# A change to a kernel

A Trainium2 kernel in Tile for eight cores. Each change is traced through the code before it is run; then its result is given, and at the end why.

## The inputs

From the reference program:

~~~python
kernel_name = 'mk_vit_tower_d1_tok_img768_r4_cad461'
~~~

The reference program's inputs, by name, type and shape, before any split over the cores:

~~~text
x: bfloat16 [64, 3, 96, 96]
L0_tok_ln1_g: bfloat16 [768]
L0_tok_ln1_b: bfloat16 [768]
L0_tok_W_lin: bfloat16 [768, 192]
L0_tok_b_lin: bfloat16 [192]
L0_tok_ln2_g: bfloat16 [192]
L0_tok_ln2_b: bfloat16 [192]
L0_tok_pos_embedding: bfloat16 [1, 37, 192]
L0_tok_cls_token: bfloat16 [1, 1, 192]
L0_attn_Wq: bfloat16 [192, 512]
L0_attn_Wk: bfloat16 [192, 512]
L0_attn_Wv: bfloat16 [192, 768]
L0_attn_Wrk: bfloat16 [32, 512]
L0_attn_r_w_bias: bfloat16 [8, 64]
L0_attn_r_r_bias: bfloat16 [8, 64]
L0_attn_Wo: bfloat16 [768, 192]
L0_attn_bo: bfloat16 [192]
L0_ffn_Wg: bfloat16 [192, 8]
L0_ffn_W1: bfloat16 [8, 192, 768]
L0_ffn_b1: bfloat16 [8, 768]
L0_ffn_W2: bfloat16 [8, 768, 192]
L0_ffn_b2: bfloat16 [8, 192]
~~~

## The kernel

This version passes the check below.

~~~python
import numpy as np
import concourse.bass as bass
from concourse import mybir
f32 = mybir.dt.float32
bf16 = mybir.dt.bfloat16
u32 = mybir.dt.uint32
Act = mybir.ActivationFunctionType
Alu = mybir.AluOpType
AX = mybir.AxisListType
NB, T, D = 8, 37, 192
NT = NB * T
GRP = [(0, 3), (3, 3), (6, 2)]
CAP = int(1.25 * 64 * T * 2 / 8)
NREL = 2 * T - 1
def input_shard_spec():
    return {"x": (("core_a", "core_b", "hbm"), None, None, None)}
def _consts():
    import ml_dtypes
    n37 = np.arange(111) % T
    cb = np.zeros((128, 128 + 4 * 111 + NREL), np.float32)
    cb[:, :128] = np.eye(128)
    o = 128
    cb[n37, o + np.arange(111)] = 1.0
    cb[37, o:o + 111] = (n37 == 0)
    cb[38, o:o + 111] = (n37 != 0)
    o += 111
    cb[40, o:o + 111] = (n37 != 0)
    o += 111
    cb[39, o:o + 111] = 1.0
    o += 111
    cb[41, o:o + 111] = 1.0
    o += 111
    pos = np.arange(-T + 1, T, dtype=np.float32)
    pr = np.exp(np.log(T + 1) / 16).astype(np.float32)
    cw = pr ** np.arange(1, 17, dtype=np.float32) - np.float32(1.0)
    emb = (cw[None] > np.abs(pos)[:, None]).astype(np.float32)
    pe = np.concatenate([emb, np.sign(pos)[:, None] * emb], -1)
    cb[:32, o:o + NREL] = pe.T
    dl = np.zeros((8, 8), np.float32)
    for p in range(8):
        dl[p, :p] = 2.0 ** -25
        dl[p, p] = -4.0
    return cb.astype(ml_dtypes.bfloat16), dl
def kernel(tc, ins, outs):
    nc = tc.nc
    out = outs[0]
    x = ins["x"]
    cb_np, dl_np = _consts()
    cb_d = nc.inline_tensor(cb_np, name="cb_const")
    dl_d = nc.inline_tensor(dl_np, name="dl_const")
    RP = 8 * NREL
    rd = nc.dram_tensor("rel_scratch", [4, 128, RP], bf16)
    nc.scalar.preload_act_table_set("natural_log_exp_and_others")
    from contextlib import ExitStack
    with ExitStack() as es:
        cp = es.enter_context(tc.sbuf_pool(name="cp", bufs=1))
        wk = es.enter_context(tc.sbuf_pool(name="wk", bufs=2))
        sm = es.enter_context(tc.sbuf_pool(name="sm", bufs=3))
        pp_cm = tc.psum_pool(name="pp", bufs=8)
        pp = pp_cm.__enter__()
        pa_cm = tc.sbuf_pool(name="pa", bufs=1)
        pa = pa_cm.__enter__()
        def persist(shape, dt, name):
            return cp.tile(shape, dt, name=name)
        def mmt(shape, name, dt=f32):
            return pp.tile(shape, dt, name=name, tag="mm", bufs=8)
        XN = [pa.tile([48, 1536], bf16, name=f"xn{c}") for c in range(3)]
        XW = [pa.tile([48, 6, 256], bf16, name=f"xw{c}") for c in range(3)]
        Wf = pa.tile([128, 2, 3, D], bf16, name="wlin")
        Gl = persist([128, 2, 3], bf16, "ln1g")
        Bl = persist([128, 2, 3], bf16, "ln1b")
        cb = persist([128, 128 + 4 * 111 + NREL], bf16, "cb")
        ROWS = persist([42, D], bf16, "rows")
        Wq = persist([96, 2, 512], bf16, "wq")
        Wk = persist([96, 2, 512], bf16, "wk_")
        Wv = persist([96, 2, 768], bf16, "wv")
        Wo = persist([96, 8, D], bf16, "wo")
        Wrk = persist([32, 512], bf16, "wrk")
        rb = persist([128, 2, 4], bf16, "rb")
        Wg = persist([96, 2, 8], bf16, "wg")
        b2 = persist([8, D], bf16, "b2")
        delta = persist([128, 8], f32, "delta")
        W1 = persist([97, 8, 2, 768], bf16, "w1")
        W2 = [persist([128, 2, 3, 2, D], bf16, f"w2_{e}") for e in range(4)]
        def xload(c, eng):
            base = x[0:1]
            eng.dma_start(out=XN[c][:], in_=bass.AP(base.tensor, base.offset + c * 9216, [[27648, NB], [1536, 6], [1, 1536]]))
        xload(0, nc.sync)
        nc.scalar.dma_start(out=cb[:], in_=cb_d[:, :])
        xload(1, nc.sync)
        nc.scalar.dma_start(out=Wf[:].rearrange("p h c n -> p h (c n)"), in_=ins["L0_tok_W_lin"][:, :].rearrange("(h p c) n -> p h (c n)", h=2, c=3))
        nc.gpsimd.dma_start(out=Gl[:], in_=ins["L0_tok_ln1_g"][:].rearrange("(h p c) -> p h c", h=2, c=3))
        nc.gpsimd.dma_start(out=Bl[:], in_=ins["L0_tok_ln1_b"][:].rearrange("(h p c) -> p h c", h=2, c=3))
        xload(2, nc.sync)
        nc.scalar.dma_start(out=ROWS[0:37], in_=ins["L0_tok_pos_embedding"][0, 0:T])
        nc.scalar.dma_start(out=Wrk[:], in_=ins["L0_attn_Wrk"][:, :])
        nc.sync.dma_start(out=Wq[:], in_=ins["L0_attn_Wq"][:].rearrange("(k p) n -> p k n", p=96))
        nc.gpsimd.dma_start(out=ROWS[37:38], in_=ins["L0_tok_cls_token"][0])
        for i, key in ((38, "L0_tok_ln2_b"), (39, "L0_attn_bo"), (40, "L0_tok_ln2_g"), (41, "L0_tok_b_lin")):
            nc.gpsimd.dma_start(out=ROWS[i:i + 1], in_=ins[key][:].unsqueeze(0))
        nc.sync.dma_start(out=Wk[:], in_=ins["L0_attn_Wk"][:].rearrange("(k p) n -> p k n", p=96))
        nc.sync.dma_start(out=Wv[:], in_=ins["L0_attn_Wv"][:].rearrange("(k p) n -> p k n", p=96))
        nc.sync.dma_start(out=Wo[:], in_=ins["L0_attn_Wo"][:].rearrange("(h p) n -> p h n", p=96))
        nc.gpsimd.dma_start(out=rb[:, 0], in_=ins["L0_attn_r_w_bias"][:].rearrange("(a c) k -> (c k) a", c=2))
        nc.gpsimd.dma_start(out=rb[:, 1], in_=ins["L0_attn_r_r_bias"][:].rearrange("(a c) k -> (c k) a", c=2))
        nc.gpsimd.dma_start(out=Wg[:], in_=ins["L0_ffn_Wg"][:].rearrange("(k p) n -> p k n", p=96))
        nc.gpsimd.dma_start(out=b2[:], in_=ins["L0_ffn_b2"][:, :])
        pid = nc.gpsimd.partition_id()
        nc.gpsimd.dma_start(out=delta[:], in_=dl_d[bass.ds(pid, 1), :].broadcast_to([128, 8]))
        for e in range(4):
            nc.gpsimd.dma_start(out=W1[0:96, 2 * e:2 * e + 2].rearrange("p e k n -> p (e k) n"), in_=ins["L0_ffn_W1"][2 * e:2 * e + 2].rearrange("e (k p) n -> p (e k) n", p=96))
        nc.gpsimd.dma_start(out=W1[96:97, :, 0], in_=ins["L0_ffn_b1"][:, :].unsqueeze(0))
        identb = cb[:, 0:128]
        sel = [cb[0:42, 128 + 111 * i:128 + 111 * (i + 1)] for i in range(4)]
        peb = cb[0:32, 128 + 444:128 + 444 + NREL]
        ones = persist([128, 128], bf16, "ones")
        nc.vector.memset(ones[:], 1.0)
        epst = persist([128, 1], f32, "epst")
        nc.vector.memset(epst[:], 1e-5)
        XT = pa.tile([128, 6, NB, T], bf16, name="xtok")
        X2 = pa.tile([128, 6, NB, T], bf16, name="xsq")
        hnT = [persist([96, 2, nb, 64], bf16, f"hnT{g}") for g, (b0, nb) in enumerate(GRP)]
        Q2 = [persist([128, 4, nb, 64], bf16, f"q2{g}") for g, (b0, nb) in enumerate(GRP)]
        KZ = [persist([128, 4, nb, 2, T], bf16, f"kz{g}") for g, (b0, nb) in enumerate(GRP)]
        rkZ = persist([128, 4, 2, NREL], bf16, "rkz")
        RK = [persist([128, 8, T], bf16, f"rk{j}") for j in range(4)]
        PP = [persist([128, 8, 64], bf16, f"pp{j}") for j in range(4)]
        PL = persist([128, 3, 9], f32, "pl")
        xT = persist([97, 2, NT], bf16, "xT")
        GW = pa.tile([128, 6, D + 1], bf16, name="gw")
        nc.vector.memset(XT[:, :, :, 0:1], 0.0)
        nc.vector.memset(X2[:, :, :, 0:1], 0.0)
        pwarm = mmt([128, 128], "warm")
        for i in range(24):
            nc.tensor.matmul(pwarm[:], lhsT=ones[:], rhs=ones[:], start=True, stop=True)
        nc.vector.memset(GW[:, :, D:D + 1], 1.0)
        nc.vector.memset(rkZ[:], 0.0)
        for g in range(3):
            nc.vector.memset(hnT[g][:, :, :, T:64], 0.0)
            nc.vector.memset(Q2[g][:, :, :, T:64], 0.0)
        for g in range(3):
            nc.vector.memset(KZ[g][0:64, :, :, 1, :], 0.0)
            nc.vector.memset(KZ[g][64:128, :, :, 0, :], 0.0)
        for j in range(4):
            nc.gpsimd.memset(RK[j][32:64], 0.0)
            nc.gpsimd.memset(RK[j][96:128], 0.0)
            nc.gpsimd.memset(PP[j][:, :, T:64], 0.0)
        nc.gpsimd.memset(PL[:], 0.0)
        nc.gpsimd.memset(xT[96:97], 1.0)
        identf = persist([128, 128], f32, "identf")
        nc.gpsimd.tensor_copy(identf[:], identb)
        rbf = persist([128, 2, 4], f32, "rbf")
        nc.gpsimd.tensor_copy(rbf[:], rb[:])
        dB = persist([128, 4], bf16, "dB")
        nc.gpsimd.tensor_tensor(out=dB[:], in0=rb[:, 0], in1=rb[:, 1], op=Alu.subtract)
        WgF = persist([96, 2, 8], f32, "wgf")
        nc.gpsimd.tensor_copy(WgF[:], Wg[:])
        b2f = persist([8, D], f32, "b2f")
        nc.gpsimd.tensor_copy(b2f[:], b2[:])
        iota = persist([128, NT], f32, "iota")
        nc.gpsimd.iota(iota[:], pattern=[[1, NT]], base=0, channel_multiplier=0, allow_small_or_imprecise_dtypes=True)
        tri = [persist([128, NT], bf16, f"tri{g}") for g in range(3)]
        for g in range(3):
            nc.gpsimd.memset(tri[g][:], 1.0)
            nc.gpsimd.affine_select(out=tri[g][:], in_=tri[g][:], pattern=[[1, NT]], compare_op=Alu.is_gt, fill=0.0, base=-111 * g, channel_multiplier=-1)
        Glf = persist([128, 2, 3], f32, "glf")
        nc.vector.tensor_copy(Glf[:], Gl[:])
        for c in range(3):
            pt = mmt([128, 12, 48], "ps_xt", bf16)
            xw = XW[c][:].rearrange("p w (a q) -> p w a q", q=16)
            xs = XN[c][:].rearrange("p (a w q) -> p w a q", w=6, q=16)
            nc.vector.tensor_copy(xw[:, 0:4], xs[:, 0:4])
            nc.scalar.copy(xw[:, 4:6], xs[:, 4:6])
            for hh in range(2):
                for w in range(6):
                    nc.tensor.transpose(pt[:, hh * 6 + w, :], XW[c][:, w, hh * 128:hh * 128 + 128], identb[:48, :48])
            for hh in range(2):
                dst = XT[:, 2 * c + hh, :, 1:T].rearrange("p b (h w) -> p b h w", w=6)
                src = pt[:, hh * 6:hh * 6 + 6, :].rearrange("p w (b h) -> p b h w", h=6)
                if hh == 0:
                    nc.vector.tensor_copy(dst, src)
                else:
                    nc.scalar.copy(dst, src)
            nc.vector.tensor_tensor(out=X2[:, 2 * c, :, 1:T], in0=XT[:, 2 * c, :, 1:T], in1=XT[:, 2 * c, :, 1:T], op=Alu.mult)
            nc.scalar.activation(X2[:, 2 * c + 1, :, 1:T], XT[:, 2 * c + 1, :, 1:T], Act.Square)
        for c in range(3):
            nc.vector.tensor_scalar(out=GW[:, 2 * c, 0:D], in0=Wf[:, 0, c], scalar1=Glf[:, 0, c:c + 1], scalar2=None, op0=Alu.mult)
            nc.scalar.activation(GW[:, 2 * c + 1, 0:D], Wf[:, 1, c], Act.Copy, scale=Glf[:, 1, c:c + 1])
        def rstd_of(var_ap, n, tag):
            l = sm.tile([128, 1], f32, name=f"ln_{tag}")
            nc.scalar.activation(l[:n], var_ap, Act.Ln, bias=epst[:n])
            yield
            r = sm.tile([128, 1], f32, name=f"rs_{tag}")
            ei = nc.scalar.activation(r[:n], l[:n], Act.Exp, scale=-0.5)
            if tag == "l4":
                e1s.append(ei)
            return r
        def lnstats(src, n, tag):
            st = sm.tile([128, 6], f32, name=f"bs_{tag}")
            nc.vector.bn_stats(out=st[:n], in_=src)
            mv = sm.tile([128, 2], f32, name=f"mv_{tag}")
            yield
            nc.vector.bn_aggr(out=mv[:n], in_=st[:n])
            yield
            r = yield from rstd_of(mv[:n, 1:2], n, tag)
            return mv, r
        h = [persist([111, D], f32, f"h{g}") for g in range(3)]
        hb = [persist([111, D], f32, f"hb{g}") for g in range(3)]
        h2 = [persist([111, D], f32, f"h2{g}") for g in range(3)]
        V = [persist([128, 384], bf16, f"v{b}") for b in range(NB)]
        OT = [persist([96, 8, nb * T], bf16, f"ot{g}") for g, (b0, nb) in enumerate(GRP)]
        RS = [persist([128, 8, NREL], bf16, f"rs{j}") for j in range(4)]
        gate = [persist([111, 8], f32, f"gate{g}") for g in range(3)]
        s_bc = persist([111, D], f32, "s_bc")
        c_bc = persist([111, D], f32, "c_bc")
        PB = persist([111, D], f32, "pb")
        g2 = persist([111, D], f32, "g2")
        bo = persist([111, D], f32, "bo")
        def img(b):
            return (0, b) if b < 3 else (1, b - 3) if b < 6 else (2, b - 6)
        e1s, tanhs = [], []
        def after(a, b):
            tc.add_manual_dep(a.ins, b.ins.name, mybir.DependencyInfo(mybir.DependencyClass.NoSync, mybir.DependencyReason.DATA), reason="order")
        def drive(gens):
            gens = list(gens)
            while gens:
                nxt = []
                for gen in gens:
                    try:
                        next(gen)
                        nxt.append(gen)
                    except StopIteration:
                        pass
                gens = nxt
        def delayed(gen, k):
            for _ in range(k):
                yield
            yield from gen
        def tables():
            ps = mmt([128, 4, NREL], "ps_rk")
            for m in range(4):
                nc.tensor.matmul(ps[:, m], lhsT=Wrk[:, m * 128:(m + 1) * 128], rhs=peb, start=True, stop=True)
            for c in range(2):
                nc.vector.tensor_copy(rkZ[c * 64:c * 64 + 64, :, c, :], ps[c * 64:c * 64 + 64])
        def rows_s():
            ps = mmt([111, D], "ps_s")
            for j in range(6):
                nc.tensor.matmul(ps[:], lhsT=ones[:, 0:111], rhs=GW[:, j, 0:D], start=(j == 0), stop=(j == 5))
            nc.scalar.copy(s_bc[:], ps[:])
            ps = mmt([111, D], "ps_c")
            nc.tensor.matmul(ps[:], lhsT=sel[3], rhs=ROWS[:], start=True, stop=False)
            for j in range(6):
                nc.tensor.matmul(ps[:], lhsT=Bl[:, j % 2, j // 2:j // 2 + 1].broadcast_to([128, 111]), rhs=Wf[:, j % 2, j // 2], start=False, stop=(j == 5))
            nc.scalar.copy(c_bc[:], ps[:])
        def rows_b():
            for i, dst in enumerate((PB, g2, bo)):
                ps = mmt([111, D], "ps_row")
                nc.tensor.matmul(ps[:], lhsT=sel[i], rhs=ROWS[:], start=True, stop=True)
                nc.scalar.copy(dst[:], ps[:])
        def tok(g):
            b0, nb = GRP[g]
            n = nb * T
            ps = mmt([111, D + 4], "ps_tok")
            for j in range(6):
                nc.tensor.matmul(ps[:n, 0:D + 1], lhsT=XT[:, j, b0:b0 + nb].rearrange("p b t -> p (b t)"), rhs=GW[:, j], start=(j == 0), stop=(j == 5))
            for j in range(6):
                nc.tensor.matmul(ps[:n, D + 2:D + 3], lhsT=X2[:, j, b0:b0 + nb].rearrange("p b t -> p (b t)"), rhs=ones[:, 0:1], start=(j == 0), stop=(j == 5))
            if g == 0:
                rows_s()
                rows_b()
            yield
            mu = sm.tile([128, 1], f32, name="mu1")
            nc.vector.tensor_scalar(out=mu[:n], in0=ps[:n, D:D + 1], scalar1=1.0 / 768, scalar2=None, op0=Alu.mult)
            yield
            mq = sm.tile([128, 1], f32, name="mq1")
            nc.vector.tensor_tensor(out=mq[:n], in0=mu[:n], in1=mu[:n], op=Alu.mult)
            yield
            vr = sm.tile([128, 1], f32, name="vr1")
            nc.vector.scalar_tensor_tensor(out=vr[:n], in0=ps[:n, D + 2:D + 3], scalar=1.0 / 768, in1=mq[:n], op0=Alu.mult, op1=Alu.subtract)
            yield
            rs = yield from rstd_of(vr[:n], n, "l1")
            yield
            nm = sm.tile([128, 1], f32, name="nm1")
            nc.vector.scalar_tensor_tensor(out=nm[:n], in0=mu[:n], scalar=-1.0, in1=rs[:n], op0=Alu.mult, op1=Alu.mult)
            yield
            t1 = wk.tile([111, D], f32, name="t1", bufs=3)
            nc.vector.scalar_tensor_tensor(out=t1[:n], in0=s_bc[:n], scalar=nm[:n], in1=c_bc[:n], op0=Alu.mult, op1=Alu.add)
            yield
            y = wk.tile([111, D], f32, name="y", bufs=3)
            nc.vector.scalar_tensor_tensor(out=y[:n], in0=ps[:n, 0:D], scalar=rs[:n], in1=t1[:n], op0=Alu.mult, op1=Alu.add)
            yield
            mv, rs = yield from lnstats(y[:n], n, "l2")
            yn = wk.tile([111, D], f32, name="yn")
            nc.vector.scalar_tensor_tensor(out=yn[:n], in0=y[:n], scalar=mv[:n, 0:1], in1=g2[:n], op0=Alu.subtract, op1=Alu.mult)
            yield
            nc.vector.scalar_tensor_tensor(out=h[g][:n], in0=yn[:n], scalar=rs[:n], in1=PB[:n], op0=Alu.mult, op1=Alu.add)
            nc.gpsimd.tensor_tensor(out=hb[g][:n], in0=h[g][:n], in1=bo[:n], op=Alu.add)
            yield
            mv, rs = yield from lnstats(h[g][:n], n, "l3")
            hn = wk.tile([111, D], bf16, name="hn")
            nc.vector.tensor_scalar(out=hn[:n], in0=h[g][:n], scalar1=mv[:n, 0:1], scalar2=rs[:n], op0=Alu.subtract, op1=Alu.mult)
            yield
            pt = mmt([96, 2, 128], "ps_hT", bf16)
            for k in range(2):
                nc.tensor.transpose(pt[:, k, 0:n], hn[:n, k * 96:(k + 1) * 96], identb[:n, :n])
            nc.scalar.copy(hnT[g][:, :, :, 0:T], pt[:, :, 0:n].rearrange("p k (b t) -> p k b t", t=T))
        def q_(g):
            b0, nb = GRP[g]
            n = nb * T
            ps = mmt([128, 4, n], "ps_q")
            for m in range(4):
                for k in range(2):
                    nc.tensor.matmul(ps[:, m], lhsT=Wq[:, k, m * 128:(m + 1) * 128], rhs=hnT[g][:, k, :, 0:T], start=(k == 0), stop=(k == 1))
            nc.vector.scalar_tensor_tensor(out=Q2[g][:, :, :, 0:T].rearrange("p m b t -> p (m b) t"), in0=ps[:].rearrange("p m (b t) -> p (m b) t", t=T), scalar=0.125, in1=rbf[:, 1, :].unsqueeze(2).broadcast_to([128, 4, n]), op0=Alu.mult, op1=Alu.add)
        def k_(g):
            b0, nb = GRP[g]
            n = nb * T
            ps = mmt([128, 4, n], "ps_k")
            for m in range(4):
                for k in range(2):
                    nc.tensor.matmul(ps[:, m], lhsT=Wk[:, k, m * 128:(m + 1) * 128], rhs=hnT[g][:, k, :, 0:T], start=(k == 0), stop=(k == 1))
            nc.scalar.copy(KZ[g][0:64, :, :, 0, :].rearrange("p m b t -> p (m b) t"), ps[0:64].rearrange("p m (b t) -> p (m b) t", t=T))
            nc.vector.tensor_copy(KZ[g][64:128, :, :, 1, :].rearrange("p m b t -> p (m b) t"), ps[64:128].rearrange("p m (b t) -> p (m b) t", t=T))
        def v_(g):
            b0, nb = GRP[g]
            for b in range(b0, b0 + nb):
                ps = mmt([128, 4, 96], "ps_v")
                for k in range(2):
                    for c in range(2):
                        wv = Wv[:, k, :].rearrange("p (a c v) -> p c a v", c=2, v=96)[:, c]
                        nc.tensor.matmul(ps[64 * c:64 * c + 64], lhsT=hnT[g][:, k, b - b0, :], rhs=wv, start=(k == 0), stop=(k == 1))
                if b % 3 == 2:
                    nc.vector.tensor_copy(V[b][:], ps[:].rearrange("p a v -> p (a v)"))
                else:
                    nc.scalar.copy(V[b][:], ps[:].rearrange("p a v -> p (a v)"))
        def rel(j):
            for u in range(2):
                ps = mmt([128, 2, 2, NREL], "ps_r")
                for i in range(2):
                    g, bi = img(2 * j + i)
                    for mm in range(2):
                        m = u * 2 + mm
                        nc.tensor.matmul(ps[64 * i:64 * i + 64, mm], lhsT=Q2[g][:, m, bi, :], rhs=rkZ[:, m], start=True, stop=True)
                dst = RS[j][:, 4 * u:4 * u + 4, :].rearrange("p h r -> p (h r)")
                srcp = ps[:].rearrange("p a b r -> p (a b r)")
                if u == 0:
                    nc.scalar.copy(dst, srcp)
                else:
                    nc.vector.tensor_copy(dst, srcp)
            nc.sync.dma_start(out=rd[j], in_=RS[j][:].rearrange("p h r -> p (h r)"))
        def rel_back(j):
            for i in range(2):
                base = rd[j]
                sk = bass.AP(base.tensor, base.offset + 64 * i * RP + T - 1, [[RP - 1, T], [NREL, 8], [1, T]])
                last = nc.sync.dma_start(out=RK[j][64 * i:64 * i + T], in_=sk)
            return last
        def attn(j):
            S = mmt([128, 8, T], "S")
            for i in range(2):
                r = slice(64 * i, 64 * i + 64)
                g, bi = img(2 * j + i)
                for m in range(4):
                    o = S[r, 2 * m:2 * m + 2, :]
                    nc.tensor.matmul(o, lhsT=Q2[g][:, m, bi, :], rhs=KZ[g][:, m, bi], start=(m == 0), stop=False, skip_group_check=True)
                    nc.tensor.matmul(o, lhsT=dB[:, m:m + 1].broadcast_to([128, 64]), rhs=KZ[g][:, m, bi], start=False, stop=False, skip_group_check=True)
                nc.tensor.matmul(S[r], lhsT=identb[:, r], rhs=RK[j][:], start=False, stop=True, skip_group_check=True)
            yield
            mx = sm.tile([128, 8], f32, name="mx")
            nc.vector.tensor_reduce(out=mx[:], in_=S[:], axis=AX.X, op=Alu.max)
            yield
            sd = wk.tile([128, 8, T], f32, name="sd")
            nc.vector.tensor_tensor(out=sd[:], in0=S[:], in1=mx[:].unsqueeze(2).broadcast_to([128, 8, T]), op=Alu.subtract)
            ex = wk.tile([128, 8, T], f32, name="ex")
            nc.scalar.activation(ex[:], sd[:], Act.Exp)
            yield
            su = sm.tile([128, 8], f32, name="su")
            nc.vector.tensor_reduce(out=su[:], in_=ex[:], axis=AX.X, op=Alu.add)
            ri = sm.tile([128, 8], f32, name="ri")
            nc.vector.reciprocal(ri[:], su[:])
            nc.gpsimd.tensor_tensor(out=PP[j][:, :, 0:T], in0=ex[:], in1=ri[:].unsqueeze(2).broadcast_to([128, 8, T]), op=Alu.mult)
            yield
            yield
            pt = mmt([128, 4, 128], "ptp", bf16)
            for m in range(4):
                nc.tensor.transpose(pt[:, m], PP[j][:, 2 * m:2 * m + 2, :].rearrange("p a s -> p (a s)"), identb)
            PT = wk.tile([128, 8, T], bf16, name="PT")
            nc.scalar.copy(PT[:], pt[:].rearrange("p m (i t) -> p (m i) t", i=2)[:, :, 0:T])
            yield
            for c in range(2):
                po = mmt([96, 4, 2, T], f"po{c}")
                for m in range(4):
                    for i in range(2):
                        nc.tensor.matmul(po[:, m, i], lhsT=V[2 * j + i][64 * c:64 * c + T, m * 96:(m + 1) * 96], rhs=PT[64 * c:64 * c + T, 2 * m + i, :], start=True, stop=True)
                def evac(dst, src):
                    if c == 0:
                        nc.vector.tensor_copy(dst, src)
                    else:
                        nc.scalar.copy(dst, src)
                if j == 1:
                    for i in range(2):
                        g, bi = img(2 + i)
                        evac(OT[g][:, c::2, bi * T:(bi + 1) * T], po[:, :, i])
                else:
                    g, bi = img(2 * j)
                    evac(OT[g][:, c::2, bi * T:(bi + 2) * T], po[:].rearrange("p m i t -> p m (i t)"))
        def wo(g):
            b0, nb = GRP[g]
            n = nb * T
            tsl = slice(b0 * T, b0 * T + n)
            ps = mmt([111, D], "ps_wo")
            for hh in range(8):
                nc.tensor.matmul(ps[:n], lhsT=OT[g][:, hh, :], rhs=Wo[:, hh], start=(hh == 0), stop=(hh == 7))
            yield
            nc.vector.tensor_tensor(out=h2[g][:n], in0=ps[:n], in1=hb[g][:n], op=Alu.add)
            yield
            mv, rs = yield from lnstats(h2[g][:n], n, "l4")
            xf = wk.tile([111, D], f32, name="xf")
            nc.vector.tensor_scalar(out=xf[:n], in0=h2[g][:n], scalar1=mv[:n, 0:1], scalar2=rs[:n], op0=Alu.subtract, op1=Alu.mult)
            yield
            pt = mmt([96, 2, 128], "ps_xT")
            for k in range(2):
                nc.tensor.transpose(pt[:, k, 0:n], xf[:n, k * 96:(k + 1) * 96], identf[:n, :n])
            xTf = wk.tile([96, 2, 111], f32, name="xTf")
            nc.vector.tensor_copy(xTf[:, :, 0:n], pt[:, :, 0:n])
            nc.scalar.copy(xT[0:96, :, tsl], pt[:, :, 0:n])
            yield
            pg = mmt([111, 8], "ps_g")
            for k in range(2):
                nc.tensor.matmul(pg[:n], lhsT=xTf[:, k, 0:n], rhs=WgF[:, k], start=(k == 0), stop=(k == 1))
            yield
            lg = sm.tile([128, 8], f32, name="lg")
            nc.vector.tensor_copy(lg[:n], pg[:n])
            yield
            m8 = sm.tile([128, 8], f32, name="m8")
            nc.vector.max(out=m8[:n], in_=lg[:n])
            yield
            df = sm.tile([128, 1], f32, name="df")
            nc.vector.tensor_tensor(out=df[:n], in0=m8[:n, 1:2], in1=m8[:n, 0:1], op=Alu.subtract)
            th = sm.tile([128, 1], f32, name="th")
            tanhs.append(nc.scalar.activation(th[:n], df[:n], Act.Tanh, scale=0.5))
            i8 = sm.tile([128, 8], u32, name="i8")
            nc.vector.max_index(out=i8[:n], in_max=m8[:n], in_values=lg[:n])
            yield
            i8f = sm.tile([128, 2], f32, name="i8f")
            nc.vector.tensor_copy(i8f[:n], i8[:n, 0:2])
            yield
            o1 = sm.tile([128, 8], f32, name="o1")
            nc.vector.tensor_scalar(out=o1[:n], in0=iota[:n, 0:8], scalar1=i8f[:n, 0:1], scalar2=None, op0=Alu.is_equal)
            w0 = sm.tile([128, 1], f32, name="w0")
            nc.vector.tensor_scalar(out=w0[:n], in0=th[:n], scalar1=-0.5, scalar2=0.5, op0=Alu.mult, op1=Alu.add)
            o2 = sm.tile([128, 8], f32, name="o2")
            nc.vector.tensor_scalar(out=o2[:n], in0=iota[:n, 0:8], scalar1=i8f[:n, 1:2], scalar2=None, op0=Alu.is_equal)
            yield
            nc.vector.tensor_scalar(out=PL[:n, g, 8:9], in0=w0[:n], scalar1=0.75, scalar2=None, op0=Alu.subtract)
            nc.vector.tensor_tensor(out=PL[:n, g, 0:8], in0=o1[:n], in1=o2[:n], op=Alu.add)
            post.append((g, n, w0, th, o1, o2))
        def gates():
            for g, n, w0, th, o1, o2 in post:
                w1 = sm.tile([128, 1], f32, name="w1")
                nc.gpsimd.tensor_scalar(out=w1[:n], in0=th[:n], scalar1=0.5, scalar2=0.5, op0=Alu.mult, op1=Alu.add)
                gt = sm.tile([128, 8], f32, name="gt")
                nc.gpsimd.tensor_scalar(out=gt[:n], in0=o1[:n], scalar1=w0[:n], scalar2=None, op0=Alu.mult)
                g2t = sm.tile([128, 8], f32, name="g2t")
                nc.gpsimd.tensor_scalar(out=g2t[:n], in0=o2[:n], scalar1=w1[:n], scalar2=None, op0=Alu.mult)
                nc.gpsimd.tensor_tensor(out=gate[g][:n], in0=g2t[:n], in1=gt[:n], op=Alu.add)
        post = []
        drive([delayed(tok(0), 0), delayed(tok(1), 2), delayed(tok(2), 4)])
        pa_cm.__exit__(None, None, None)
        pb = es.enter_context(tc.sbuf_pool(name="pb", bufs=1, reuse_waits="tile"))
        tables()
        q_(0)
        q_(1)
        rel(0)
        k_(0)
        q_(2)
        rel(1)
        rel(2)
        v_(0)
        rel(3)
        for j in range(4):
            last = rel_back(j)
        for e in range(4):
            dw = nc.sync.dma_start(out=W2[e][:].rearrange("p e k r n -> p (e k) (r n)"), in_=ins["L0_ffn_W2"][2 * e:2 * e + 2].rearrange("e (k p r) n -> p (e k) (r n)", p=128, r=2))
            after(dw, last)
        k_(1)
        v_(1)
        k_(2)
        v_(2)
        drive([delayed(attn(j), j) for j in range(4)])
        drive([delayed(wo(g), g) for g in range(3)])
        pp_cm.__exit__(None, None, None)
        G = persist([128, 8, 27], f32, "G")
        grp8 = [list(range(8))]
        with tc.collective(replica_groups=grp8, shared_outs=[G[:]], sems=1) as cc:
            (recv,) = cc.sems
            cc.remote_dma_broadcast_einops(G[:], PL[:].rearrange("p a b -> p (a b)"), remote_sem=recv, repeat="R p f -> S p R f")
            cc.wait_inc(recv, 16, acquire=[G[:]])
        pre = nc.scalar.preload_act_table_set("gelu_and_others")
        for i_ in e1s:
            after(pre, i_)
        for i_ in tanhs:
            after(i_, pre)
        gates()
        pq_cm = tc.psum_pool(name="pq", bufs=1, reuse_waits="tile")
        pq = pq_cm.__enter__()
        Hs = [pb.tile([128, 6, NT], bf16, name=f"hs{e}") for e in range(8)]
        def up(e, c0, c1):
            for q in range(3):
                ph = pq.tile([128, 2, 512], f32, name="ph", tag="ph", bufs=3)
                for r in range(2):
                    cs = slice(q * 256 + r, q * 256 + 256, 2)
                    nc.tensor.matmul(ph[:, r, c0:c1], lhsT=W1[:, e, 0, cs], rhs=xT[:, 0, c0:c1], start=True, stop=False)
                    nc.tensor.matmul(ph[:, r, c0:c1], lhsT=W1[0:96, e, 1, cs], rhs=xT[0:96, 1, c0:c1], start=False, stop=True)
                after(nc.scalar.activation(Hs[e][:, 2 * q:2 * q + 2, c0:c1], ph[:, :, c0:c1], Act.Gelu), pre)
        acc = [persist([111, D], f32, f"acc{g}") for g in range(3)]
        OB = [persist([nb * T, D], bf16, f"ob{g}") for g, (b0, nb) in enumerate(GRP)]
        OUTR = [pb.tile([nb * T, 8, D], bf16, name=f"outr{g}") for g, (b0, nb) in enumerate(GRP)]
        for e in range(3):
            up(e, 0, 222)
        for e in range(3):
            up(e, 222, NT)
        pw = pq.tile([128, NT], f32, name="pw", tag="pr", bufs=1)
        for g, (b0, nb) in enumerate(GRP):
            n = nb * T
            nc.tensor.transpose(pw[:, b0 * T:b0 * T + n], PL[:n, g, 8:9].broadcast_to([n, 128]), identf[:n, :n])
        OW = persist([128, NT], f32, "OW")
        nc.vector.tensor_copy(OW[:], pw[:])
        C = [pb.tile([128, NT], bf16, name=f"C{q}") for q in range(27)]
        Mb = persist([128, 27, 8], bf16, "Mb")
        nc.vector.tensor_copy(Mb[:, 24:27], PL[:, :, 0:8])
        for g in range(3):
            c1 = wk.tile([128, NT], f32, name="c1")
            nc.vector.scalar_tensor_tensor(out=c1[:], in0=OW[:], scalar=PL[:, g, 8:9], in1=tri[g][:], op0=Alu.is_equal, op1=Alu.mult)
            nc.vector.scalar_tensor_tensor(out=C[24 + g][:], in0=OW[:], scalar=PL[:, g, 8:9], in1=c1[:], op0=Alu.is_lt, op1=Alu.add)
        Gv = G[:].rearrange("p r (a b) -> p r a b", b=9)
        nc.vector.tensor_copy(Mb[:, 0:24].rearrange("p (r a) e -> p r a e", a=3), Gv[:, :, :, 0:8])
        Ga = persist([128, 8, 3], f32, "Ga")
        nc.vector.tensor_tensor(out=Ga[:], in0=Gv[:, :, :, 8], in1=delta[:].unsqueeze(2).broadcast_to([128, 8, 3]), op=Alu.add)
        for q in range(24):
            nc.vector.tensor_scalar(out=C[q][:], in0=OW[:], scalar1=Ga[:, q // 3, q % 3:q % 3 + 1], scalar2=None, op0=Alu.is_lt)
        for e in range(3, 7):
            up(e, 0, NT)
        pr = pq.tile([8, NT], f32, name="pr", tag="pr2", bufs=1)
        for i, q in enumerate([24, 25, 26] + list(range(24))):
            nc.tensor.matmul(pr[:], lhsT=Mb[:, q], rhs=C[q][:], start=(i == 0), stop=(i == 26))
        kT = persist([8, NT], f32, "kT")
        nc.vector.tensor_scalar(out=kT[:], in0=pr[:], scalar1=float(CAP), scalar2=None, op0=Alu.is_lt)
        up(7, 0, NT)
        pq_cm.__exit__(None, None, None)
        pz = es.enter_context(tc.psum_pool(name="pz", bufs=8, reuse_waits="tile"))
        def pzt(shape, name):
            return pz.tile(shape, f32, name=name, tag="z", bufs=8)
        of = out[:].rearrange("(r b) t d -> r (b t) d", r=8)
        def keep(g):
            b0, nb = GRP[g]
            n = nb * T
            ts = slice(b0 * T, b0 * T + n)
            pk = pzt([111, 8], "pk")
            nc.tensor.transpose(pk[:n], kT[:, ts], identf[:8, :8])
            nc.vector.tensor_tensor(out=gate[g][:n], in0=gate[g][:n], in1=pk[:n], op=Alu.mult)
            yield
            pk = pzt([8, 128], "pk2")
            nc.tensor.transpose(pk[:, :n], gate[g][:n], identf[:n, :n])
            gT = sm.tile([8, 128], f32, name="gT")
            nc.vector.tensor_copy(gT[:, :n], pk[:, :n])
            yield
            pk = pzt([111, D], "pk3")
            nc.tensor.matmul(pk[:n], lhsT=gT[:, :n], rhs=b2f[:], start=True, stop=True)
            nc.vector.tensor_tensor(out=acc[g][:n], in0=h2[g][:n], in1=pk[:n], op=Alu.add)
        def down(g):
            b0, nb = GRP[g]
            n = nb * T
            ts = slice(b0 * T, b0 * T + n)
            for e in range(8):
                py = pzt([111, D], "py")
                for m in range(6):
                    nc.tensor.matmul(py[:n], lhsT=Hs[e][:, m, ts], rhs=W2[e // 2][:, e % 2, m // 2, m % 2], start=(m == 0), stop=(m == 5))
                if g == 0 and e == 0:
                    drive([keep(0), keep(1), keep(2)])
                dst = OB[g][:] if e == 7 else acc[g][:n]
                nc.vector.scalar_tensor_tensor(out=dst, in0=py[:n], scalar=gate[g][:n, e:e + 1], in1=acc[g][:n], op0=Alu.mult, op1=Alu.add)
            with tc.collective(replica_groups=grp8, shared_outs=[OUTR[g][:]], sems=1) as cc:
                (recv,) = cc.sems
                cc.remote_dma_broadcast_einops(OUTR[g][:], OB[g][:], remote_sem=recv, repeat="R p f -> S p R f")
                cc.wait_inc(recv, 16, acquire=[OUTR[g][:]])
            nc.sync.dma_start(out=of[:, ts].rearrange("r p d -> p r d"), in_=OUTR[g][:])
        for g in range(3):
            down(g)
~~~

## The check

Each version is built for the chip and then run in the instruction-level simulator with its race detector on. The run must end, and the outputs must be finite and agree with the reference within bounds. A version can fail by a data race, a semaphore race, a deadlock, NaN or inf, wrong values, a read of memory that it has not written, or a refusal by the build. The simulator fills memory that was never written with NaN and refuses most reads of bytes that still belong to an earlier tile. Tile gives a tile its slot at its first write; tiles of one tag take their slots in the order in which the code first writes them, while other ready work may be reordered; a deadlock over slots is found when the kernel is built.

## Change 1, to the kernel above

~~~diff
--- before.py
+++ after.py
@@ -93,18 +93,18 @@
         nc.gpsimd.dma_start(out=Bl[:], in_=ins["L0_tok_ln1_b"][:].rearrange("(h p c) -> p h c", h=2, c=3))
         xload(2, nc.sync)
         nc.scalar.dma_start(out=ROWS[0:37], in_=ins["L0_tok_pos_embedding"][0, 0:T])
-        nc.scalar.dma_start(out=Wrk[:], in_=ins["L0_attn_Wrk"][:, :])
+        nc.sync.dma_start(out=ROWS[37:38], in_=ins["L0_tok_cls_token"][0])
+        for i, key in ((38, "L0_tok_ln2_b"), (39, "L0_attn_bo"), (40, "L0_tok_ln2_g"), (41, "L0_tok_b_lin")):
+            (nc.scalar if i % 2 else nc.sync).dma_start(out=ROWS[i:i + 1], in_=ins[key][:].unsqueeze(0))
+        nc.sync.dma_start(out=Wrk[:], in_=ins["L0_attn_Wrk"][:, :])
         nc.sync.dma_start(out=Wq[:], in_=ins["L0_attn_Wq"][:].rearrange("(k p) n -> p k n", p=96))
-        nc.gpsimd.dma_start(out=ROWS[37:38], in_=ins["L0_tok_cls_token"][0])
-        for i, key in ((38, "L0_tok_ln2_b"), (39, "L0_attn_bo"), (40, "L0_tok_ln2_g"), (41, "L0_tok_b_lin")):
-            nc.gpsimd.dma_start(out=ROWS[i:i + 1], in_=ins[key][:].unsqueeze(0))
+        nc.sync.dma_start(out=rb[:, 0], in_=ins["L0_attn_r_w_bias"][:].rearrange("(a c) k -> (c k) a", c=2))
+        nc.sync.dma_start(out=rb[:, 1], in_=ins["L0_attn_r_r_bias"][:].rearrange("(a c) k -> (c k) a", c=2))
         nc.sync.dma_start(out=Wk[:], in_=ins["L0_attn_Wk"][:].rearrange("(k p) n -> p k n", p=96))
         nc.sync.dma_start(out=Wv[:], in_=ins["L0_attn_Wv"][:].rearrange("(k p) n -> p k n", p=96))
+        nc.sync.dma_start(out=Wg[:], in_=ins["L0_ffn_Wg"][:].rearrange("(k p) n -> p k n", p=96))
+        nc.sync.dma_start(out=b2[:], in_=ins["L0_ffn_b2"][:, :])
         nc.sync.dma_start(out=Wo[:], in_=ins["L0_attn_Wo"][:].rearrange("(h p) n -> p h n", p=96))
-        nc.gpsimd.dma_start(out=rb[:, 0], in_=ins["L0_attn_r_w_bias"][:].rearrange("(a c) k -> (c k) a", c=2))
-        nc.gpsimd.dma_start(out=rb[:, 1], in_=ins["L0_attn_r_r_bias"][:].rearrange("(a c) k -> (c k) a", c=2))
-        nc.gpsimd.dma_start(out=Wg[:], in_=ins["L0_ffn_Wg"][:].rearrange("(k p) n -> p k n", p=96))
-        nc.gpsimd.dma_start(out=b2[:], in_=ins["L0_ffn_b2"][:, :])
         pid = nc.gpsimd.partition_id()
         nc.gpsimd.dma_start(out=delta[:], in_=dl_d[bass.ds(pid, 1), :].broadcast_to([128, 8]))
         for e in range(4):
@@ -130,9 +130,11 @@
         GW = pa.tile([128, 6, D + 1], bf16, name="gw")
         nc.vector.memset(XT[:, :, :, 0:1], 0.0)
         nc.vector.memset(X2[:, :, :, 0:1], 0.0)
-        pwarm = mmt([128, 128], "warm")
-        for i in range(24):
-            nc.tensor.matmul(pwarm[:], lhsT=ones[:], rhs=ones[:], start=True, stop=True)
+        wz = persist([128, 512], bf16, "wz")
+        nc.gpsimd.memset(wz[:], 0.0)
+        pwarm = mmt([128, 512], "warm")
+        for i in range(15):
+            nc.tensor.matmul(pwarm[:], lhsT=ones[:], rhs=wz[:], start=True, stop=True)
         nc.vector.memset(GW[:, :, D:D + 1], 1.0)
         nc.vector.memset(rkZ[:], 0.0)
         for g in range(3):
@@ -166,11 +168,14 @@
         Glf = persist([128, 2, 3], f32, "glf")
         nc.vector.tensor_copy(Glf[:], Gl[:])
         for c in range(3):
+            nc.vector.tensor_scalar(out=GW[:, 2 * c, 0:D], in0=Wf[:, 0, c], scalar1=Glf[:, 0, c:c + 1], scalar2=None, op0=Alu.mult)
+            nc.vector.tensor_scalar(out=GW[:, 2 * c + 1, 0:D], in0=Wf[:, 1, c], scalar1=Glf[:, 1, c:c + 1], scalar2=None, op0=Alu.mult)
+        for c in range(3):
             pt = mmt([128, 12, 48], "ps_xt", bf16)
             xw = XW[c][:].rearrange("p w (a q) -> p w a q", q=16)
             xs = XN[c][:].rearrange("p (a w q) -> p w a q", w=6, q=16)
-            nc.vector.tensor_copy(xw[:, 0:4], xs[:, 0:4])
-            nc.scalar.copy(xw[:, 4:6], xs[:, 4:6])
+            nc.vector.tensor_copy(xw[:, 0:3], xs[:, 0:3])
+            nc.scalar.copy(xw[:, 3:6], xs[:, 3:6])
             for hh in range(2):
                 for w in range(6):
                     nc.tensor.transpose(pt[:, hh * 6 + w, :], XW[c][:, w, hh * 128:hh * 128 + 128], identb[:48, :48])
@@ -181,11 +186,7 @@
                     nc.vector.tensor_copy(dst, src)
                 else:
                     nc.scalar.copy(dst, src)
-            nc.vector.tensor_tensor(out=X2[:, 2 * c, :, 1:T], in0=XT[:, 2 * c, :, 1:T], in1=XT[:, 2 * c, :, 1:T], op=Alu.mult)
-            nc.scalar.activation(X2[:, 2 * c + 1, :, 1:T], XT[:, 2 * c + 1, :, 1:T], Act.Square)
-        for c in range(3):
-            nc.vector.tensor_scalar(out=GW[:, 2 * c, 0:D], in0=Wf[:, 0, c], scalar1=Glf[:, 0, c:c + 1], scalar2=None, op0=Alu.mult)
-            nc.scalar.activation(GW[:, 2 * c + 1, 0:D], Wf[:, 1, c], Act.Copy, scale=Glf[:, 1, c:c + 1])
+            nc.vector.tensor_tensor(out=X2[:, 2 * c:2 * c + 2], in0=XT[:, 2 * c:2 * c + 2], in1=XT[:, 2 * c:2 * c + 2], op=Alu.mult)
         def rstd_of(var_ap, n, tag):
             l = sm.tile([128, 1], f32, name=f"ln_{tag}")
             nc.scalar.activation(l[:n], var_ap, Act.Ln, bias=epst[:n])
@@ -207,7 +208,7 @@
         h = [persist([111, D], f32, f"h{g}") for g in range(3)]
         hb = [persist([111, D], f32, f"hb{g}") for g in range(3)]
         h2 = [persist([111, D], f32, f"h2{g}") for g in range(3)]
-        V = [persist([128, 384], bf16, f"v{b}") for b in range(NB)]
+        V = [persist([128, 768], bf16, f"v{j}") for j in range(4)]
         OT = [persist([96, 8, nb * T], bf16, f"ot{g}") for g, (b0, nb) in enumerate(GRP)]
         RS = [persist([128, 8, NREL], bf16, f"rs{j}") for j in range(4)]
         gate = [persist([111, 8], f32, f"gate{g}") for g in range(3)]
@@ -247,6 +248,7 @@
             for j in range(6):
                 nc.tensor.matmul(ps[:], lhsT=ones[:, 0:111], rhs=GW[:, j, 0:D], start=(j == 0), stop=(j == 5))
             nc.scalar.copy(s_bc[:], ps[:])
+        def rows_c():
             ps = mmt([111, D], "ps_c")
             nc.tensor.matmul(ps[:], lhsT=sel[3], rhs=ROWS[:], start=True, stop=False)
             for j in range(6):
@@ -267,7 +269,6 @@
                 nc.tensor.matmul(ps[:n, D + 2:D + 3], lhsT=X2[:, j, b0:b0 + nb].rearrange("p b t -> p (b t)"), rhs=ones[:, 0:1], start=(j == 0), stop=(j == 5))
             if g == 0:
                 rows_s()
-                rows_b()
             yield
             mu = sm.tile([128, 1], f32, name="mu1")
             nc.vector.tensor_scalar(out=mu[:n], in0=ps[:n, D:D + 1], scalar1=1.0 / 768, scalar2=None, op0=Alu.mult)
@@ -284,7 +285,7 @@
             nc.vector.scalar_tensor_tensor(out=nm[:n], in0=mu[:n], scalar=-1.0, in1=rs[:n], op0=Alu.mult, op1=Alu.mult)
             yield
             t1 = wk.tile([111, D], f32, name="t1", bufs=3)
-            nc.vector.scalar_tensor_tensor(out=t1[:n], in0=s_bc[:n], scalar=nm[:n], in1=c_bc[:n], op0=Alu.mult, op1=Alu.add)
+            nc.gpsimd.scalar_tensor_tensor(out=t1[:n], in0=s_bc[:n], scalar=nm[:n], in1=c_bc[:n], op0=Alu.mult, op1=Alu.add)
             yield
             y = wk.tile([111, D], f32, name="y", bufs=3)
             nc.vector.scalar_tensor_tensor(out=y[:n], in0=ps[:n, 0:D], scalar=rs[:n], in1=t1[:n], op0=Alu.mult, op1=Alu.add)
@@ -298,7 +299,10 @@
             yield
             mv, rs = yield from lnstats(h[g][:n], n, "l3")
             hn = wk.tile([111, D], bf16, name="hn")
-            nc.vector.tensor_scalar(out=hn[:n], in0=h[g][:n], scalar1=mv[:n, 0:1], scalar2=rs[:n], op0=Alu.subtract, op1=Alu.mult)
+            nb_ = sm.tile([128, 1], f32, name="nb_")
+            nc.vector.scalar_tensor_tensor(out=nb_[:n], in0=mv[:n, 0:1], scalar=-1.0, in1=rs[:n], op0=Alu.mult, op1=Alu.mult)
+            yield
+            nc.scalar.activation(hn[:n], h[g][:n], Act.Identity, bias=nb_[:n], scale=rs[:n])
             yield
             pt = mmt([96, 2, 128], "ps_hT", bf16)
             for k in range(2):
@@ -321,18 +325,19 @@
                     nc.tensor.matmul(ps[:, m], lhsT=Wk[:, k, m * 128:(m + 1) * 128], rhs=hnT[g][:, k, :, 0:T], start=(k == 0), stop=(k == 1))
             nc.scalar.copy(KZ[g][0:64, :, :, 0, :].rearrange("p m b t -> p (m b) t"), ps[0:64].rearrange("p m (b t) -> p (m b) t", t=T))
             nc.vector.tensor_copy(KZ[g][64:128, :, :, 1, :].rearrange("p m b t -> p (m b) t"), ps[64:128].rearrange("p m (b t) -> p (m b) t", t=T))
-        def v_(g):
-            b0, nb = GRP[g]
-            for b in range(b0, b0 + nb):
-                ps = mmt([128, 4, 96], "ps_v")
+        def v_(j):
+            hs2 = wk.tile([96, 2, 2, 64], bf16, name="hs2", bufs=4)
+            for i in range(2):
+                g, bi = img(2 * j + i)
+                nc.gpsimd.tensor_copy(hs2[:, :, i], hnT[g][:, :, bi])
+            for u in range(2):
+                ps = mmt([128, 384], "ps_v")
                 for k in range(2):
-                    for c in range(2):
-                        wv = Wv[:, k, :].rearrange("p (a c v) -> p c a v", c=2, v=96)[:, c]
-                        nc.tensor.matmul(ps[64 * c:64 * c + 64], lhsT=hnT[g][:, k, b - b0, :], rhs=wv, start=(k == 0), stop=(k == 1))
-                if b % 3 == 2:
-                    nc.vector.tensor_copy(V[b][:], ps[:].rearrange("p a v -> p (a v)"))
+                    nc.tensor.matmul(ps[:], lhsT=hs2[:, k].rearrange("p i t -> p (i t)"), rhs=Wv[:, k, u * 384:(u + 1) * 384], start=(k == 0), stop=(k == 1))
+                if u == 0:
+                    nc.vector.tensor_copy(V[j][:, 0:384], ps[:])
                 else:
-                    nc.scalar.copy(V[b][:], ps[:].rearrange("p a v -> p (a v)"))
+                    nc.scalar.copy(V[j][:, 384:768], ps[:])
         def rel(j):
             for u in range(2):
                 ps = mmt([128, 2, 2, NREL], "ps_r")
@@ -380,17 +385,19 @@
             nc.gpsimd.tensor_tensor(out=PP[j][:, :, 0:T], in0=ex[:], in1=ri[:].unsqueeze(2).broadcast_to([128, 8, T]), op=Alu.mult)
             yield
             yield
-            pt = mmt([128, 4, 128], "ptp", bf16)
-            for m in range(4):
-                nc.tensor.transpose(pt[:, m], PP[j][:, 2 * m:2 * m + 2, :].rearrange("p a s -> p (a s)"), identb)
+            pt = mmt([128, 8, 64], "ptp", bf16)
+            for i in range(2):
+                r = slice(64 * i, 64 * i + 64)
+                for hh in range(8):
+                    nc.tensor.transpose(pt[r, hh, :], PP[j][r, hh, :], identb[r, r])
             PT = wk.tile([128, 8, T], bf16, name="PT")
-            nc.scalar.copy(PT[:], pt[:].rearrange("p m (i t) -> p (m i) t", i=2)[:, :, 0:T])
+            nc.scalar.copy(PT[:], pt[:, :, 0:T])
             yield
             for c in range(2):
                 po = mmt([96, 4, 2, T], f"po{c}")
                 for m in range(4):
                     for i in range(2):
-                        nc.tensor.matmul(po[:, m, i], lhsT=V[2 * j + i][64 * c:64 * c + T, m * 96:(m + 1) * 96], rhs=PT[64 * c:64 * c + T, 2 * m + i, :], start=True, stop=True)
+                        nc.tensor.matmul(po[:, m, i], lhsT=V[j][64 * i:64 * i + T, (2 * m + c) * 96:(2 * m + c + 1) * 96], rhs=PT[64 * i:64 * i + T, 2 * m + c, :], start=True, stop=True)
                 def evac(dst, src):
                     if c == 0:
                         nc.vector.tensor_copy(dst, src)
@@ -464,28 +471,31 @@
                 nc.gpsimd.tensor_scalar(out=g2t[:n], in0=o2[:n], scalar1=w1[:n], scalar2=None, op0=Alu.mult)
                 nc.gpsimd.tensor_tensor(out=gate[g][:n], in0=g2t[:n], in1=gt[:n], op=Alu.add)
         post = []
-        drive([delayed(tok(0), 0), delayed(tok(1), 2), delayed(tok(2), 4)])
+        rows_c()
+        toks = [tok(0), tok(1), tok(2)]
+        for t_ in toks:
+            next(t_)
+        rows_b()
+        tables()
+        drive([delayed(toks[0], 0), delayed(toks[1], 2), delayed(toks[2], 4)])
         pa_cm.__exit__(None, None, None)
         pb = es.enter_context(tc.sbuf_pool(name="pb", bufs=1, reuse_waits="tile"))
-        tables()
         q_(0)
         q_(1)
         rel(0)
-        k_(0)
         q_(2)
         rel(1)
         rel(2)
-        v_(0)
         rel(3)
+        for g in range(3):
+            k_(g)
         for j in range(4):
             last = rel_back(j)
         for e in range(4):
             dw = nc.sync.dma_start(out=W2[e][:].rearrange("p e k r n -> p (e k) (r n)"), in_=ins["L0_ffn_W2"][2 * e:2 * e + 2].rearrange("e (k p r) n -> p (e k) (r n)", p=128, r=2))
             after(dw, last)
-        k_(1)
-        v_(1)
-        k_(2)
-        v_(2)
+        for j in range(4):
+            v_(j)
         drive([delayed(attn(j), j) for j in range(4)])
         drive([delayed(wo(g), g) for g in range(3)])
         pp_cm.__exit__(None, None, None)
~~~

### Trace

1. The hunks in order.
- Loads: `ROWS[37:42]`, `Wrk`, `rb`, `Wg`, `b2` move to the sync and scalar queues.
- Warm-up: new `wz` [128, 512]; `pwarm` becomes 512 f32 columns, 15 matmuls.
- `GW` scaling moves before the transposes and is all on vector; `xw` splits 3/3; one squaring covers two `X2` planes, column 0 included.
- `V` becomes four tiles [128, 768].
- `rows_c` is split from `rows_s`; `rows_b` leaves `tok`.
- `t1` moves to gpsimd; `hn` becomes a scalar Identity with a new `nb_`.
- `v_` takes a pair j and stages `hs2` (bufs=4).
- `attn`: `ptp` is [128, 8, 64] bf16 with 64-row transposes; `po` takes operands at partitions 64*i.
- Driver: `rows_c`, three `next`, `rows_b`, `tables`, drive; then k_ after rel, and v_ last.

2. Loads. `ROWS` rows 37 to 41 each get one writer, the same five keys as before. `rb` keeps its `"(a c) k -> (c k) a"` view and both halves. No load casts: `rb`, `Wg` and `b2` are bf16 tiles that previously took DMAs from the same sources. All destinations are traced ahead of their readers (`rbf`, `WgF`, `b2f`, `rows_c`), and Tile orders a reader after the DMA. Nothing open here.

3. Warm-up. `wz` is written by `nc.gpsimd.memset(wz[:], 0.0)` before the matmul. `pwarm` is 512*4 = 2048 bytes, exactly one bank. Nothing reads it, and the slot is released after matmul 15.

4. Does the wider square read unwritten bytes? `XT[:, 2c:2c+2]` covers t = 0, written by `nc.vector.memset(XT[:, :, :, 0:1], 0.0)`, and t = 1..36, written by the two evacuations of trip c. For c = 0 these are planes 0 and 1; for c = 2, planes 4 and 5. Squared zero is zero, so X2 column 0 stays right. `GW` reads `Wf` and `Glf`, both traced earlier, and column D is memset.

5. Can the reordered front end run out of PSUM slots? The tag `mm` has eight. The order is `ps_c` (freed by its copy), tok(0) `ps_tok`, `ps_s` (freed), then `ps_tok` of 1 and 2, three `ps_row`, one `ps_rk`. Only the three `ps_tok` stay open across yields; each later ends at its `y` instruction, which needs `s_bc`, `c_bc` and `rs`. All those producers are traced before the drive. `ps_hT` in each generator needs one more slot. At most four long holders against eight leaves no cycle.

6. `c_bc` is written in `rows_c` before `t1` reads it; `PB`, `g2` and `bo` are written in `rows_b` before the drive reaches `yn`. The `t1` operands `s_bc`, `nm` and `c_bc` all lie in SBUF, so the ban on GpSimd touching PSUM is not met. Whether that engine takes this fused form, the Trainium skill does not say.

7. `hn`: `nb_` = -mean*rstd, and Identity(h*rstd + nb_) = (h - mean)*rstd. Both pointer operands have n rows written. The values agree with the old form.

8. `v_(j)`: `hs2` row block i is image 2j+i: j = 0 gives images 0 and 1, j = 1 gives (0,2) and (1,0), j = 3 gives (2,0) and (2,1). All 64 tokens are written, since `hnT` columns T:64 are memset. The `lhsT` is [96, 128], the output [128, 384] f32 = 1536 bytes, one bank. Thus V[j] row 64i+t holds image 2j+i, and column h*96+v holds head h. Both halves are evacuated, so every byte that `po` reads exists.

9. `ptp`: for each i and hh, `nc.tensor.transpose(pt[r, hh, :], PP[j][r, hh, :], identb[r, r])`. `PP` row 64i+t, column s becomes `pt` row 64i+s, column t. The diagonal block of the identity is itself an identity on the same partitions. The tile is 8*64*2 = 1024 bytes, within one bank. Row tiles 0 and 64 write the same bank, but partitions 0-63 and 64-127, so no quadrant is common. AWS's wording on row tiles forbids even sharing the bank at the same time, while the Trainium skill's PSUM page reports the measured error for one bank and quadrant. This place is doubtful by the stricter wording.

10. `po` values: head 2m+c uses `V[j][64i:64i+T, (2m+c)*96:...]` against `PT[64i:64i+T, 2m+c, :]`, contracted over the 37 keys of image i. The `OT` evacuation then reads po[:, m, i] as before. The arithmetic is right.

11. `po` placement: may two matmuls in flight write one bank from different row tiles? In the old code `64 * c` fixed the row position for a whole `po{c}`: po0 was written only from rows 0, po1 only from rows 64, each in its own bank. Now the position is `64 * i`, and `po = mmt([96, 4, 2, T], f"po{c}")` is 4*2*37*4 = 1184 bytes, one bank. Trip m = 0, i = 0 starts at partition 0, K = 37, a 64-row tile at row 0; trip m = 0, i = 1 starts at partition 64, the row tile at 64. Both write partitions 0-95 of that same bank, columns 0-36 and 37-73. Trips m = 1 through m = 3 alternate likewise, for both c and all four j.

12. Does anything order them? They are adjacent TensorE instructions with no wait between them. The TensorE page of the Trainium skill has matmuls in distinct row groups run concurrently, about 4 ns apart, so issue order does not separate their writes. Disjoint columns do not help: the PSUM page of the Trainium skill gives a collision for two row tiles writing one bank and quadrant, with error 1004 at four or more columns; here there are 37. Tile gives such a pair queue order only, which is insufficient precisely across row tiles. The question stays open and becomes the finding.

13. Remaining places. `tables` running earlier needs only `Wrk`, `cb` and the `rkZ` memset, all traced. `k_` after `rel` still precedes `attn`, and every `v_` precedes it. `hs2` has four buffers for four trips, so none is reused. New SBUF is about 1 KiB for `wz` and 2 KiB for `hs2`, with `V` unchanged at 6144 bytes in total; the growth is small.

14. Weighing. The values, slots and initialisation trace as correct. The `po` matmuls put row tiles 0 and 64 into one bank and the same quadrants, back to back with no wait, on every schedule that keeps code order. The transposes into `ptp` come slightly earlier and share only the bank. Both are PSUM conflicts, so the forecast is an unordered access in PSUM. What could upset it is a race detector that does not model row tiles.

Verdict before the run: it fails with a data race (chance of passing: 15 in 100).

### Result

The version was refused by the build.

~~~text
ValueError: I-448: Engine Pool is invalid for TensorScalarPtr instruction. Must be DVE. A scalar_tensor_tensor runs only on the Vector engine (DVE), and the compiler refuses the program. Use nc.vector.scalar_tensor_tensor
~~~

## Trying a fix

I-448 says that Pool, the GpSimd engine, cannot take the TensorScalarPtr instruction made from a `scalar_tensor_tensor`, which belongs to DVE alone. In `tok`, the change turned the `t1` line from `nc.vector.scalar_tensor_tensor` into `nc.gpsimd.scalar_tensor_tensor`. It is the only such call on gpsimd in the kernel; the new `nb_` line calls vector. Step 6 left open whether the engine takes the fused form, and the build answers that it does not. A repair has to form `s_bc * nm + c_bc` without the fused instruction on Pool. Returning the line to vector would also do, but would drop the move to gpsimd. `gates` already runs `tensor_scalar` with a per-partition scalar, and `tensor_tensor`, on gpsimd, so this pair keeps the placement.

~~~diff
--- before.py
+++ after.py
@@ -286,5 +286,6 @@
             yield
             t1 = wk.tile([111, D], f32, name="t1", bufs=3)
-            nc.gpsimd.scalar_tensor_tensor(out=t1[:n], in0=s_bc[:n], scalar=nm[:n], in1=c_bc[:n], op0=Alu.mult, op1=Alu.add)
+            nc.gpsimd.tensor_scalar(out=t1[:n], in0=s_bc[:n], scalar1=nm[:n], scalar2=None, op0=Alu.mult)
+            nc.gpsimd.tensor_tensor(out=t1[:n], in0=t1[:n], in1=c_bc[:n], op=Alu.add)
             yield
             y = wk.tile([111, D], f32, name="y", bufs=3)
~~~

Both instructions use forms that `gates` already has accepted on gpsimd. They read only SBUF, and Tile orders the add after the product and `y` after the add. No tile or slot is added, and the product and sum stay f32. The remaining risk is the one in steps 11 and 12: `po` matmuls from row tiles 0 and 64 enter one PSUM bank. The refusal hid whether the detector reports them, which keeps the chance near even. Chance of passing: 54 in 100.

The patched version failed with a data race.

~~~text
concourse.bass_interp.WorkerRaceCondition: Worker process crashed during simulation: 1 (exit code 1), 2 (exit code 1), 3 (exit code 1), 4 (exit code 1), 5 (exit code 1), 6 (exit code 1), 7 (exit code 1), 8 (exit code 1)
Worker 1 raised bass_rust.PsumBankConflict: PSUM bank conflict (core 0): PE WRITE(po0_867) and the earlier PE WRITE(po0_867) both use PSUM bank 4, partitions 0-31, and nothing orders them: the earlier instruction is PE instruction #596 and engine PE is only synchronized with PE instructions through #594. PSUM collision: two Tensor Engine matmuls from different row tiles (stationary operands at SBUF partitions 0 and 64, tiling mode 64x128) write the same PSUM bank quadrant (partitions 0-95 and 0-95) without ordering. The PE array runs different row tiles of one tiling mode concurrently; on trn2 [cut]
[cut]
~~~

### A second try, on top of the first

The first fault is gone: the program now builds, and the fault it hid, the one of steps 11 and 12, shows. Two PE writes of `po0_867` meet in PSUM bank 4, their stationary operands at partitions 0 and 64 in mode 64x128; #596 is the earlier, and PE is synchronized only through #594. The rest of the message is cut. The changed `po` matmul takes `V[j][64 * i:64 * i + T, ...]`, so i = 0 and i = 1 use different row tiles, yet both fill partitions 0-95 of one `po`. Formerly `64 * c` gave each `po` one row tile. A repair needs a tile per i, since swapping the loops would still leave one unordered switch. `po1` has the same slip and is mended with it. The `ptp` transposes write disjoint quadrants and stay.

~~~diff
--- before.py
+++ after.py
@@ -396,8 +396,8 @@
             yield
             for c in range(2):
-                po = mmt([96, 4, 2, T], f"po{c}")
+                po = [mmt([96, 4, T], f"po{c}{i}") for i in range(2)]
                 for m in range(4):
                     for i in range(2):
-                        nc.tensor.matmul(po[:, m, i], lhsT=V[j][64 * i:64 * i + T, (2 * m + c) * 96:(2 * m + c + 1) * 96], rhs=PT[64 * i:64 * i + T, 2 * m + c, :], start=True, stop=True)
+                        nc.tensor.matmul(po[i][:, m], lhsT=V[j][64 * i:64 * i + T, (2 * m + c) * 96:(2 * m + c + 1) * 96], rhs=PT[64 * i:64 * i + T, 2 * m + c, :], start=True, stop=True)
                 def evac(dst, src):
                     if c == 0:
@@ -405,11 +405,7 @@
                     else:
                         nc.scalar.copy(dst, src)
-                if j == 1:
-                    for i in range(2):
-                        g, bi = img(2 + i)
-                        evac(OT[g][:, c::2, bi * T:(bi + 1) * T], po[:, :, i])
-                else:
-                    g, bi = img(2 * j)
-                    evac(OT[g][:, c::2, bi * T:(bi + 2) * T], po[:].rearrange("p m i t -> p m (i t)"))
+                for i in range(2):
+                    g, bi = img(2 * j + i)
+                    evac(OT[g][:, c::2, bi * T:(bi + 1) * T], po[i][:])
         def wo(g):
             b0, nb = GRP[g]
~~~

Each `po[i]` is a live tile in its own bank and is written from one row tile only; a later owner of that bank waits for its evacuation. Each `po` pair takes two of the eight `mm` slots and is evacuated at once, beside at most about three `S` tiles, so no slot cycle follows. Each image lands in the same `OT` columns as before. The `ptp` transposes precede `po` in the code and were not named; an unseen later fault remains the risk. Chance of passing: 84 in 100.

The patched version passed the check.

The pass confirms that the pair of gpsimd instructions builds and that one `po` tile per `i` clears the PSUM conflict; it was not run on a chip. The patch cures both faults and gives up the fused `t1` instruction and the two-image evacuation for j != 1. "A repair needs a tile per i" is too strong: a wait between the row positions would also order them.

## Why change 1 failed

The first message gives the build rule: a `scalar_tensor_tensor` is accepted on the Vector engine only. `tok` runs for all three groups, so the build always ends before any race or value is examined. The passing kernel kept these operands on `nc.vector`, which protected them.

The second fault rests on a rule that the PSUM page of the Trainium skill reports as measured: two matmuls from different row tiles of one tiling mode may not write one bank and quadrant at the same time. Disjoint columns do not help, since a collision goes by bank and quadrant and not by address. Queue order on the tensor engine does not keep them apart. In the passing kernel each `po{c}` was written from one row position, with a bank of its own, which protected it. The patched version again has one row position for each `po` tile.

On a chip. The build refuses this version, so no program exists and nothing reaches a chip.

The trace in hindsight. Step 6 met the refused line, checked that `c_bc` is written first and that the operands lie in SBUF, left the form itself open and moved on, so the forecast left a build refusal out. The printed signs were that every other `scalar_tensor_tensor` is on `nc.vector`, while the compute work on Pool is `tensor_tensor`, `tensor_scalar`, copies, memsets, `iota` and `affine_select`.

Steps 11 and 12 hold. Their race was hidden by the refusal and appeared once the first try let the program build, so the doubt in step 14 whether the detector models row tiles is answered. The `ptp` transposes of step 9 stay unchanged in the patched version and passed the simulator, which settles nothing about the chip. The sentence "Both are PSUM conflicts" in step 14 goes too far for them: step 9 found a shared bank with no common quadrant and called the place only doubtful, and the detector reported nothing there.

Step 5's bound of "At most four long holders" is safe: a generator writes its `ps_hT` only after `y` has read its `ps_tok` for the last time, so the three generators hold at most three such slots at once. Its sentence "All those producers are traced before the drive" is false for `rs`, which each generator traces inside the drive, though still ahead of its own `y`.

Step 2's ground for "No load casts" does not carry. The earlier loads of `rb`, `Wg` and `b2` were on `nc.gpsimd`, whose DMAs may cast, so they could not show that the sync queue would take them. The patched version keeps the moved loads and passes, so the conclusion holds.

To carry over. When an instruction moves from `nc.vector` to `nc.gpsimd`, check that Pool accepts that instruction form and not only that its operands are in SBUF: `scalar_tensor_tensor` is refused there, while a plain `tensor_tensor` with add, subtract or mult is accepted on the float tiles of this kernel. When matmul operands move to other start partitions, check that no two row tiles of one tiling mode write one PSUM bank and quadrant without a wait or an explicit drain between them; a build refusal can hide that race.
